# A change to a kernel

A Trainium2 kernel in raw Bass. Each change is traced through the code before it is run; then its result is given, and at the end why.

## The inputs

From the reference program:

~~~python
kernel_name = 'mk_sandwich_d1_jaxref_r4_e6cff5'
~~~

The reference program's inputs, by name, type and shape:

~~~text
L0_attn_x: float32 [8, 2048, 256]
L0_attn_Wk: float32 [256, 256]
L0_attn_Wq: float32 [256, 256]
L0_attn_Wv: float32 [256, 256]
L0_attn_Wo: float32 [256, 256]
L0_attn_bo: float32 [256]
L0_ffn_W_r: float32 [256, 256]
L0_ffn_W_k: float32 [256, 256]
L0_ffn_W_v: float32 [256, 256]
L0_ffn_mu_r: float32 [256]
L0_ffn_mu_k: float32 [256]
~~~

## The kernel

This version passes the check below. Parts that the changes do not touch are left out, as marked.

~~~python
from contextlib import ExitStack
import concourse.bass as bass
from concourse import mybir
F32 = mybir.dt.float32
F16 = mybir.dt.float16
ALU = mybir.AluOpType
ACT = mybir.ActivationFunctionType
AX = mybir.AxisListType
P = 128
HALF = P // 2
def sandwich(nc, x, Wk, Wq, Wv, Wo, bo, W_r, W_k, W_v, mu_r, mu_k, out):
    B, L, A = x.shape
    H, HS, M, ITERS = 16, 16, 64, 6
    KB = A // P
    HB = H // KB
    PAIRS, PB = H // 2, H // 2 // KB
    CH = 512
    NC, NT = L // CH, CH // P
    DEN = L // M
    TM = P // DEN
    EPS = 1e-5
    QSCALE = HS ** -0.5
    assert HS * HB == P and M == HALF and NC == 4 and NT == 4
    ctx = ExitStack()
    with ctx:
        def sb(name, shape, dt=F32, c=ctx):
            return c.enter_context(nc.sbuf_tensor(name, shape, dt))
        def sem(name):
            return ctx.enter_context(nc.semaphore(name))
        bank = [ctx.enter_context(nc.psum_tensor(f"bank{i}", [P, 512], F32)) for i in range(2)]
# ... lines 31 to 43 stand in the diff
        eye15 = sb("eye15", [P, M], F16)
        eye13 = sb("eye13", [P, M], F16)
        WS = 16.0
        w16 = sb("w16", [P, 3, 2, KB, A], F16)
# ... lines 48 to 52 left out
        mu = sb("mu", [P, 2, KB])
        const_made = sem("const_made")
        weights_in = sem("weights_in")
# ... lines 56 to 64 stand in the diff
        ROWS = range(GR)
        NTL = NC * NT
        wq = sb("wq", [P, KB, A], c=part1)
# ... lines 68 to 84 left out
        X = [sb(f"X{s}", [P, PAIRS, M], c=part1) for s in ROWS]
# ... lines 86 to 134 left out
        part2 = ctx.enter_context(ExitStack())
        block = ctx.enter_context(nc.Block())
        part1.close()
# ... lines 138 to 145 stand in the diff
        q_stack = sb("q_stack", [P, PAIRS, P], F16, c=part2)
# ... lines 147 to 157 stand in the diff
        rr3 = sb("rr3", [P, PAIRS], c=part2)
        un = sb("un", [P, PAIRS, HS], c=part2)
        zt = sb("zt", [P, PAIRS, M], c=part2)
        wbd = sb("wbd", [P, PAIRS, 2, HS], c=part2)
        p1 = sb("p1", [P, PAIRS, CH], c=part2)
        oT = sb("oT", [P, KB, CH], c=part2)
        yy = sb("yy", [P, NT, A], c=part2)
        xres = sb("xres", [P, NT, A], c=part2)
        xm = [sb(f"xm{i}", [P, NT, A], c=part2) for i in range(3)]
# ... lines 167 to 175 left out
        def hold(eng):
            eng.sem_inc(held[eng.engine], 1)
        class Norm:
# ... lines 179 to 201 left out
            def root(self, act, g, c):
# ... lines 203 to 207 left out
                nc.scalar.activation(self.rstd[c % self.copies][:, :], self.ln[:, :], ACT.Exp,
                                     scale=-0.5).then_inc(self.rstd_made, 1)
# ... lines 210 to 220 left out
        setup2 = sem("setup2")
# ... lines 222 to 224 left out
        bank_drained = [sem(f"bank{i}_drained") for i in range(2)]
        wide_full = [sem(f"wide{i}_full") for i in range(2)]
        wide_drained = [sem(f"wide{i}_drained") for i in range(2)]
        acc_full = [sem(f"acc{i}_full") for i in range(2)]
        acc_drained = [sem(f"acc{i}_drained") for i in range(2)]
        x_hi = sem("x_hi")
        q_hi = sem("q_hi")
        k_hi = sem("k_hi")
# ... lines 233 to 246 stand in the diff
        xm_made = sem("xm_made")
        x2h_read = sem("x2h_read")
        carry = sem("carry")
        dx_made = sem("dx_made")
        xr_made = sem("xr_made")
        xk_made = sem("xk_made")
        sg_ln = sem("sg_ln")
        sg_made = sem("sg_made")
# ... lines 255 to 277 stand in the diff
                "V": (1, 0, 0), "D": (1, 0, 0), "E": (0, 2, 0), "H": (1, 0, 1), "O": (1, 0, 0), "N": (0, 0, 0),
                "XA": (0, 0, 0), "OA": (0, 0, 0), "NA": (0, 0, 0), "TA": (0, 0, 0), "GA": (0, 0, 0),
                "GB": (0, 0, 0), "GS": (0, 0, 0), "T": (1, 0, 0), "G1": (1, 0, 1), "G2": (1, 0, 0),
                ("G1", NC - 1): (2, 0, 0)}
        def gate_key_banks(at, c):
            u = at["G1", c]
            if c < NC - 1:
                return acc, acc_full, acc_drained, u.acc
            return bank, bank_full, bank_drained, u.bank + 1
# ... lines 287 to 297 left out
        def part2_program(eng, stage):
            at, _ = uses(PRO, (0, 0, 0))
            for key in PRO:
                if key[0] in stage:
                    stage[key[0]](at, 0, key[1])
            with eng.Fori(0, B - 1) as b:
                base = [p + b * n for p, n in zip(pro_n, body_n)]
                at, _ = uses(BODY, base)
                for key in BODY:
                    if key[0] in stage:
                        stage[key[0]](at, b + 1 if key[0] in NEXT else b, key[1])
            base = [p + (B - 1) * n for p, n in zip(pro_n, body_n)]
            at, _ = uses(LAST, base)
            for key in LAST:
                if key[0] in stage:
                    stage[key[0]](at, B - 1, key[1])
        @block.sync
        def _(sp):
# ... lines 316 to 338 left out
            sp.wait_ge(p_pe, len(pe_steps) * B // GR)
            sp.wait_ge(setup2, 8)
            def load_q(b):
                load_bd(q_bd, False, 0, b, q_bd_in)
                src = lm_dram[bass.ds(b, 1)].rearrange("a p (t w k m) -> p (a t) w k m", t=2, w=2, k=KB)
                for slot, t in enumerate((0, 1, 0)):
                    for h in range(HB):
                        q, j = h // 2, h % 2
                        r = slice(32 * slot + HS * j, 32 * slot + HS * (j + 1))
                        sp.dma_start(q_stack[r, q::PB, j * M:(j + 1) * M],
                                     src[h * HS:(h + 1) * HS, t, 0, :, :]).then_inc(q_stack_in, 16)
            def load_bd(dst, lo, key, b, done):
                n = 2 if lo else 1
                src = lm_dram[bass.ds(b, 1)].rearrange("a p (t w k m) -> p (a t) w k m", t=2, w=2, k=KB)
                for h in range(HB):
# ... lines 354 to 359 stand in the diff
                    hold(sp)
                src = x[bass.ds(b, 1), c * CH:(c + 1) * CH, :].rearrange("a (t p) n -> p (a t) n", p=P)
                sp.dma_start(xin[c % 2][:, :, :], src).then_inc(x_in[c % 2], 16)
            def stage_X(at, b, c):
                if c == 0:
                    if not isinstance(b, int):
                        sp.wait_ge(m3_max, b)
                        hold(sp)
                    load_bd(kA_bd, False, 1, b, kA_bd_in)
                    if isinstance(b, int):
                        load_q(b)
                if isinstance(b, int):
                    load_x(b, c)
# ... lines 373 to 378 stand in the diff
                hold(sp)
                for slot, src in enumerate((kh, kh, kl)):
                    for q in range(PB):
                        sp.dma_start(k_stack[32 * slot:32 * slot + 32, q::PB, c * CH:(c + 1) * CH],
                                     src[32 * q:32 * q + 32, :, :]).then_inc(k_stack_in, 16)
            def stage_F(at, b, c):
# ... lines 385 to 394 stand in the diff
                if not isinstance(b, int):
                    load_x(b + 1, 0)
                    load_x(b + 1, 1)
                    sp.wait_ge(q_bd_free, b + 1)
                    hold(sp)
                    load_q(b + 1)
            def stage_E(at, b, c):
                sp.wait_ge(xm_made, b * NC + c)
                hold(sp)
                src = x[bass.ds(b, 1), c * CH:(c + 1) * CH, :].rearrange("a (t p) n -> p (a t) n", p=P)
                sp.dma_start(xres[:, :, :], src).then_inc(res_in[c % 2], 16)
            def stage_GA(at, b, c):
                sp.wait_ge(fin_made, b * NC + c + 1)
# ... lines 408 to 415 stand in the diff
        def _(pool):
            g = nc.gpsimd
            g.memset(ident[:, :], 0.0).then_inc(const_made, 1)
            g.memset(pool_w[:, :], 1.0 / DEN).then_inc(const_made, 1)
# ... lines 420 to 426 stand in the diff
            o = M - TM
            g.affine_select(out=pool_w[:, :], in_=pool_w[:, :], compare_op=ALU.is_ge, fill=0.0, base=DEN * o,
                            pattern=[[-DEN, 2 * M - TM]], channel_multiplier=1).then_inc(const_made, 1)
            pool.wait_ge(const_made, 8)
            g.affine_select(out=pool_w[:, :], in_=pool_w[:, :], compare_op=ALU.is_ge, fill=0.0,
                            base=DEN - 1 - DEN * o, pattern=[[DEN, 2 * M - TM]],
                            channel_multiplier=-1).then_inc(const_made, 1)
            g.affine_select(out=head_mask[:, :], in_=head_mask[:, :], compare_op=ALU.is_ge, fill=0.0, base=0,
                            pattern=[[-HS, HB]], channel_multiplier=1).then_inc(const_made, 1)
            pool.wait_ge(const_made, 10)
            g.affine_select(out=head_mask[:, :], in_=head_mask[:, :], compare_op=ALU.is_ge, fill=0.0,
                            base=HS - 1, pattern=[[HS, HB]], channel_multiplier=-1).then_inc(const_made, 1)
            op = ones_pair[:, :].rearrange("p (h d) -> p h d", h=2)
            g.affine_select(out=op, in_=op, compare_op=ALU.is_ge, fill=0.0, base=0,
                            pattern=[[-M, 2], [0, HS]], channel_multiplier=1).then_inc(const_made, 1)
# ... lines 442 to 450 stand in the diff
                for t in (XT_bd, ST_bd, ZT_bd):
                    g.memset(t[s][:, :, :, :], 0.0).then_inc(p_zero, 1)
            pool.wait_ge(p_pe, len(pe_steps) * B // GR)
            pool.wait_ge(p_dve, len(dve_steps) * B // GR)
            pool.wait_ge(lm_out, 16 * B)
# ... lines 456 to 470 stand in the diff
                pool.wait_ge(norm_y.applied, n + 1)
                pool.wait_ge(fin_made, b * NC + max(c - 2, 0))
                g.tensor_tensor(xm[c % 3][:, :, :], yy[:, :, :], xres[:, :, :],
                                ALU.add).then_inc(xm_made, 1)
            def stage_T(at, b, c):
                u, n = at["T", c].bank, b * NC + c
                pool.wait_ge(xk_made, n)
                pool.wait_ge(carry, n + 1)
                for k in range(KB):
                    pool.wait_ge(bank_drained[k], u + 1)
                g.tensor_tensor(xkT[:, :, :], x2T[:, :, 1:CH + 1], x2T[:, :, 0:CH],
                                ALU.subtract).then_inc(dx_made, 1)
            def stage_GA(at, b, c):
# ... lines 484 to 488 left out
        def _(act):
            sc = nc.scalar
# ... lines 491 to 498 left out
            with act.Fori(0, B // GR) as i:
# ... lines 500 to 553 left out
                for s in ROWS:
# ... lines 555 to 557 left out
                    act.dma_start(zt_dram[bass.ds(n, 1)].rearrange("a p n -> p (a n)"),
                                  X[s][:, :, :].rearrange("p a m -> p (a m)")).then_inc(zt_out, 16)
            act.wait_ge(p_pe, len(pe_steps) * B // GR)
            act.wait_ge(p_dve, len(dve_steps) * B // GR)
            act.wait_ge(lm_out, 16 * B)
            act.wait_ge(zt_out, 16 * B)
            def stage_X(at, b, c):
                if not (isinstance(b, int) and c < 2):
                    act.wait_ge(norm_x.applied, b * NC + c - 1)
                norm_x.root(act, b * NC + c, c)
            def stage_R(at, b, c):
                u = at["R", c].bank
                for k in range(KB):
# ... lines 571 to 581 stand in the diff
                    sc.activation(kh[:, k, :], acc[k][:, :], ACT.Copy, scale=1.0 / WS).then_inc(k_hi, 1)
                for j in range(2):
                    act.wait_ge(bank_full[j], u + 2)
                    sc.activation(vv[:, c * NT + 2 * j:c * NT + 2 * j + 2, :],
                                  bank[j][:, :].rearrange("p (t n) -> p t n", t=2), ACT.Copy, scale=1.0 / WS)\
                        .then_inc(bank_drained[j], 1)
            def stage_F(at, b, c):
                u = at["F", 0].wide
                for t in range(c * NT, (c + 1) * NT):
                    act.wait_ge(wide_full[t % 2], u + t // 2 + 1)
                    if t >= 2:
                        act.wait_ge(e3_read, b * (NC * NT - 1) + t - 1)
                    sc.activation(e3[t % 2][:, :], wide[t % 2][:, :], ACT.Exp).then_inc(wide_drained[t % 2], 1)
            def stage_W(at, b, c):
                a = at["W", 0].acc
                act.wait_ge(acc_full[0], a + 1)
                sc.activation(uT[:, :], acc[0][:, 0:KB * P], ACT.Copy).then_inc(acc_drained[0], 1)
                act.wait_ge(acc_full[1], a + 1)
                sc.activation(rs3[:, :], acc[1][:, 0:256], ACT.Copy).then_inc(acc_drained[1], 1)
            def stage_V(at, b, c):
                u = at["V", 0].bank
                for j in range(2):
                    r = slice(j * HALF, (j + 1) * HALF)
                    act.wait_ge(bank_full[j], u + 1)
                    act.wait_ge(setup2, 8)
                    sc.activation(wbd[r, :, j, :], bank[j][r, 0:PAIRS * HS].rearrange("p (a d) -> p a d", a=PAIRS),
# ... lines 608 to 625 stand in the diff
                    sc.activation(oT[:, k, :], bank[k][:, :], ACT.Ln).then_inc(bank_drained[k], 1)
                    act.wait_ge(bank_drained[k], u + 1)
                    sc.activation(oT[:, k, :], oT[:, k, :], ACT.Exp, scale=-1.0).then_inc(rc_made, 1)
# ... lines 629 to 632 left out
            def stage_T(at, b, c):
                u, n = at["T", c].bank, b * NC + c
                act.wait_ge(carry, n + 1)
                for k in range(KB):
                    act.wait_ge(bank_full[k], u + 1)
                    sc.activation(x2T[:, k, 1:CH + 1], bank[k][:, :], ACT.Copy).then_inc(bank_drained[k], 1)
            def stage_G1(at, b, c):
# ... lines 640 to 645 left out
                src, full, drained, a = gate_key_banks(at, c)
# ... lines 647 to 649 left out
            def stage_GB(at, b, c):
# ... lines 651 to 655 left out
                for j in range(2):
                    act.wait_ge(bank_drained[j], u + 1)
                sc.activation(sg[:, :, :], sg[:, :, :], ACT.Ln, bias=1.0).then_inc(sg_ln, 1)
                act.wait_ge(sg_ln, n + 1)
                sc.activation(sg[:, :, :], sg[:, :, :], ACT.Exp, scale=-1.0).then_inc(sg_made, 1)
            def stage_GA(at, b, c):
# ... lines 662 to 664 left out
            part2_program(act, {"X": stage_X, "GB": stage_GB, "R": stage_R, "A": stage_A, "V": stage_V,
                                "D": stage_D, "F": stage_F, "W": stage_W, "E": stage_E, "H": stage_H,
                                "OA": stage_OA, "NA": stage_NA, "T": stage_T, "G1": stage_G1, "GA": stage_GA})
        @block.vector
        def _(dve):
            v = nc.vector
            dve.wait_ge(const_made, NCONST)
# ... lines 672 to 677 stand in the diff
                dve.wait_ge(w16_hi, w + 1)
                v.scalar_tensor_tensor(out=w16[:, w, 1, :, :], in0=src[:, :, :], scalar=WS, in1=w16[:, w, 0, :, :],
                                       op0=ALU.mult, op1=ALU.subtract).then_inc(w16_lo, 1)
# ... lines 681 to 683 left out
            with dve.Fori(0, B // GR) as i:
# ... lines 685 to 797 left out
            dve.wait_ge(p_pe, len(pe_steps) * B // GR)
            dve.wait_ge(lm_out, 16 * B)
            dve.wait_ge(zt_out, 16 * B)
            def stage_X(at, b, c):
                dve.wait_ge(x_in[c % 2], 16 * (b * 2 + c // 2 + 1))
                norm_x.stats(dve, xin[c % 2], b * NC + c, c)
            def stage_XA(at, b, c):
                if not (isinstance(b, int) and c < 2):
                    dve.wait_ge(xhat_read, b * NC + c - 1)
                norm_x.apply(dve, xhat[c % 2], xin[c % 2], b * NC + c, c)
            def stage_R(at, b, c):
                for k in range(KB):
                    dve.wait_ge(x_hi, (b * NC + c) * KB + k + 1)
                    v.tensor_tensor(xT[:, 1, k, :], bank[k][:, :], xT[:, 0, k, :],
# ... lines 812 to 821 stand in the diff
                    v.scalar_tensor_tensor(out=kl[:, k, :], in0=acc[k][:, :], scalar=1.0 / WS, in1=kh[:, k, :],
                                           op0=ALU.mult, op1=ALU.subtract).then_inc(acc_drained[k], 1)
            def row_maxima(at, b, c, half):
                u = at[f"B{half + 1}", c]
                for j in (2 * half, 2 * half + 1):
                    dve.wait_ge(wide_full[j % 2], u.wide + 1)
                    v.tensor_reduce(m3[:, 2 * j:2 * j + 2, c], wide[j % 2][:, :].rearrange("p (a n) -> p a n", a=2),
                                    AX.X, ALU.max).then_inc(wide_drained[j % 2], 1)
            def token_maxima(at, b, c, half):
# ... lines 831 to 837 stand in the diff
                dve.wait_ge(wide_drained[1], u.wide)
                v.tensor_reduce(m3m[:, :], m3[:, :, :], AX.X, ALU.max).then_inc(m3_max, 1)
                dve.wait_ge(setup2, 8)
                for k in range(KB):
                    dve.wait_ge(bank_full[k], u.bank + 1)
                    v.tensor_scalar(q_stack[3 * 32:P, k * PB:(k + 1) * PB, :],
                                    bank[k][3 * 32:P, :].rearrange("p (a n) -> p a n", a=PB), -1.0, None,
                                    ALU.mult).then_inc(bank_drained[k], 1)
            def stage_W(at, b, c):
                u = at["W", 0].bank
                dve.wait_ge(bank_full[1], u + 1)
                v.reciprocal(rr3[:, :], bank[1][:, 0:PAIRS]).then_inc(bank_drained[1], 1)
                dve.wait_ge(bank_full[0], u + 1)
                dve.wait_ge(bank_drained[1], u + 1)
# ... lines 852 to 857 left out
            def stage_H(at, b, c):
                a, n = at["H", c].acc, b * NC + c
                for k in range(KB):
                    dve.wait_ge(acc_full[k], a + 1)
                    dve.wait_ge(rc_made, n * KB + k + 1)
                    v.tensor_tensor(oT[:, k, :], acc[k][:, :], oT[:, k, :], ALU.mult).then_inc(acc_drained[k], 1)
# ... lines 864 to 908 left out
            def stage_GA(at, b, c):
# ... lines 910 to 920 left out
        def _(pe):
            mm = nc.tensor.matmul
            tr = nc.tensor.transpose
# ... lines 924 to 1009 left out
                            pe.wait_ge(p_act, of(act_steps, i, "ZTbd", it, s))
                            product(pb[s][1], ZT_bd[s], ST_d[s]).then_inc(p_pe, 1)
                        product(pb[s][0], ST_bd[s], ZT_d[s]).then_inc(p_pe, 1)
# ... lines 1013 to 1018 stand in the diff
                pe.wait_ge(norm_x.applied, n + 1)
                for k in range(KB):
                    pe.wait_ge(bank_drained[k], u.bank)
                    for t in range(NT):
                        ins = tr(bank[k][:, t * P:(t + 1) * P], xhat[c % 2][:, t, k * P:(k + 1) * P], ident[:, :])
                    ins.then_inc(bank_full[k], 1)
            def stage_A(at, b, c):
                u = at["A", c]
                for o in range(KB):
                    pe.wait_ge(bank_drained[o], u.bank)
                for w, dst, drained, n, full in ((0, bank, bank_drained, u.bank, bank_full),
                                                 (1, acc, acc_drained, u.acc, acc_full)):
                    for o in range(KB):
                        pe.wait_ge(drained[o], n)
                        for i, (k, wt, xt) in enumerate(TERMS):
                            ins = mm(dst[o][:, :], w16[:, w, wt, k, o * P:(o + 1) * P], xT[:, xt, k, :],
                                     start=(i == 0), stop=(i == len(TERMS) - 1))
                            if w == 0 and o == 0 and i == 0:
                                ins.then_inc(xhat_read, 1)
                        ins.then_inc(full[o], 1)
                for j in range(2):
                    pe.wait_ge(bank_drained[j], u.bank + 1)
                    for t in range(2):
                        tok = slice((2 * j + t) * P, (2 * j + t + 1) * P)
                        for i, (k, wt, xt) in enumerate(TERMS):
                            ins = mm(bank[j][:, t * A:(t + 1) * A], xT[:, xt, k, tok], w16[:, 2, wt, k, :],
                                     start=(i == 0), stop=(i == len(TERMS) - 1))
                    ins.then_inc(bank_full[j], 1)
            def row_maxima(at, b, c, half):
                u, a0 = at[f"B{half + 1}", c], at["A", c]
                span = slice(c * CH, (c + 1) * CH)
                for k in range(KB):
                    pe.wait_ge(acc_drained[k], a0.acc + 1)
                if c == 0:
                    pe.wait_ge(q_bd_in, 16 * HB * (b + 1))
                for j in (2 * half, 2 * half + 1):
                    pe.wait_ge(wide_drained[j % 2], u.wide)
# ... lines 1056 to 1060 left out
                    ins.then_inc(wide_full[j % 2], 1)
            def token_maxima(at, b, c, half):
                u = at[f"C{half + 1}", c]
                for k in range(KB):
                    pe.wait_ge(bank_drained[k], at["A", c].bank + 1)
                if c == 0:
# ... lines 1067 to 1075 stand in the diff
                u = at["M", 0]
                for j in range(2):
                    pe.wait_ge(bank_drained[j], u.bank)
                    pe.wait_ge(wide_drained[j], u.wide)
                    pe.wait_ge(acc_drained[j], u.acc)
                pe.wait_ge(m3_max, b + 1)
                for k in range(KB):
                    for q in range(PB):
                        a = k * PB + q
                        ins = mm(bank[k][3 * 32:P, q * P:(q + 1) * P], m3m[:, a:a + 1].to_broadcast([P, 32]),
                                 ident[:, :], start=True, stop=True)
                    ins.then_inc(bank_full[k], 1)
            def stage_F(at, b, c):
# ... lines 1089 to 1112 left out
                for t in range(c * NT, (c + 1) * NT):
                    pe.wait_ge(wide_drained[t % 2], u.wide + t // 2)
                    tok = slice(t * P, (t + 1) * P)
# ... lines 1116 to 1123 left out
            def stage_W(at, b, c):
# ... lines 1125 to 1138 left out
            def stage_V(at, b, c):
                u, w = at["V", 0].bank, at["W", 0].bank + 1
                pe.wait_ge(zt_in, 16 * (b + 1))
                pe.wait_ge(bank_drained[0], w)
                for j in range(2):
                    pe.wait_ge(bank_drained[j], u)
                hold(pe)
                for j in range(2):
                    r = slice(j * HALF, (j + 1) * HALF)
                    for a in range(PAIRS):
                        ins = mm(bank[j][r, a * HS:(a + 1) * HS], zt[r, a, :], un[r, a, :], start=True, stop=True)
                    ins.then_inc(bank_full[j], 1)
            def stage_D(at, b, c):
                u = at["D", c]
# ... lines 1153 to 1185 stand in the diff
                        pe.wait_ge(bank_drained[k], u.bank)
                        pe.wait_ge(acc_drained[k], u.acc)
                    for a in (2 * j, 2 * j + 1):
                        r = slice(32 * (a % PB), 32 * (a % PB) + 32)
# ... lines 1190 to 1197 stand in the diff
                        s_.then_inc(bank_full[k], 1)
                        o_.then_inc(acc_full[k], 1)
            def stage_O(at, b, c):
                u, h = at["O", c].bank, at["H", c].acc
                for k in range(KB):
                    pe.wait_ge(acc_drained[k], h + 1)
                for j in range(2):
                    pe.wait_ge(bank_drained[j], u)
                    for t in range(2):
                        dst = bank[j][:, t * A:(t + 1) * A]
                        tok = slice((2 * j + t) * P, (2 * j + t + 1) * P)
# ... lines 1209 to 1219 left out
            def stage_G1(at, b, c):
                u, n = at["G1", c].bank, b * NC + c
                pe.wait_ge(xr_made, n + 1)
                for j in range(2):
                    pe.wait_ge(bank_drained[j], u)
                    for t in range(2):
                        tok = slice((2 * j + t) * P, (2 * j + t + 1) * P)
# ... lines 1227 to 1233 left out
                dst, full, drained, a = gate_key_banks(at, c)
# ... lines 1235 to 1240 left out
            def stage_G2(at, b, c):
                u, n = at["G2", c].bank, b * NC + c
                pe.wait_ge(ka_made, n + 1)
                for j in range(2):
                    pe.wait_ge(bank_drained[j], u)
                    for t in range(2):
                        tok = slice((2 * j + t) * P, (2 * j + t + 1) * P)
# ... lines 1248 to 1273 left out
~~~

## The check

Each version is built for the chip and then run in the instruction-level simulator with its race detector on. The run must end, and the outputs must be finite and agree with the reference within bounds. A version can fail by a data race, a semaphore race, a deadlock, NaN or inf, wrong values, a read of memory that it has not written, or a refusal by the build. The simulator fills memory that was never written with NaN and refuses most reads of bytes that still belong to an earlier tile.

## Change 1, to the kernel above

~~~diff
--- before.py
+++ after.py
@@ -31,13 +31,15 @@
         wide = [ctx.enter_context(nc.psum_tensor(f"wide{i}", [P, 1024], F32)) for i in range(2)]
         acc = [ctx.enter_context(nc.psum_tensor(f"acc{i}", [P, 512], F32)) for i in range(2)]
         lm_dram = nc.dram_tensor("landmarks", [B, P, 4 * KB * M], F16).ap()
+        q_dram = nc.dram_tensor("queries", [B, 2, A, L], F16).ap()
+        m_dram = nc.dram_tensor("maxima", [B, H, L], F16).ap()
         zt_dram = nc.dram_tensor("inverse", [B, P, PAIRS * M], F32).ap()
         ident = sb("ident", [P, P])
         pool_w = sb("pool_w", [P, 2 * M - TM])
         head_mask = sb("head_mask", [P, HB])
         ones_pair = sb("ones_pair", [P, 2 * HS])
         ones32 = sb("ones32", [P, 32])
-        neg_sel = sb("neg_sel", [P, PAIRS, P], F16)
+        kE_st = sb("kE_st", [P, PAIRS, P], F16)
         eye = sb("eye", [P, M])
         ident16 = sb("ident16", [P, P], F16)
         eye7 = sb("eye7", [P, M], F16)
@@ -56,9 +58,10 @@
         w16_hi = sem("w16_hi")
         w16_lo = sem("w16_lo")
         eyes_made = sem("eyes_made")
+        sel_made = sem("sel_made")
         wT_full = sem("wT_full")
         wT_drained = sem("wT_drained")
-        NCONST = 15
+        NCONST = 14
         NW = 7 + 1 + 2
         part1 = ctx.enter_context(ExitStack())
         GR = 4
@@ -138,8 +141,9 @@
         xin = [sb(f"xin{i}", [P, NT, A], c=part2) for i in range(2)]
         xhat = [sb(f"xhat{i}", [P, NT, A], c=part2) for i in range(2)]
         xT = sb("xT", [P, 2, KB, CH], F16, c=part2)
-        qh = sb("qh", [P, KB, L], F16, c=part2)
-        ql = sb("ql", [P, KB, L], F16, c=part2)
+        qh = [sb(f"qh{i}", [P, KB, CH], F16, c=part2) for i in range(2)]
+        ql = sb("ql", [P, KB, CH], F16, c=part2)
+        qE = [sb(f"qE{i}", [P, PAIRS, CH], F16, c=part2) for i in range(2)]
         kh = sb("kh", [P, KB, CH], F16, c=part2)
         kl = sb("kl", [P, KB, CH], F16, c=part2)
         k_stack = sb("k_stack", [P, PAIRS, L], F16, c=part2)
@@ -147,11 +151,10 @@
         vv = sb("vv", [P, L // P, A], c=part2)
         m3 = sb("m3", [P, PAIRS, NC], c=part2)
         m3m = sb("m3m", [P, PAIRS], c=part2)
-        m1 = sb("m1", [P, L // P, H], c=part2)
+        m1 = sb("m1", [P, 2, NT, H], c=part2)
         m1T = sb("m1T", [P, CH], F16, c=part2)
         q_bd = sb("q_bd", [P, 1, KB, HB, M], F16, c=part2)
         kA_bd = sb("kA_bd", [P, 1, KB, HB, M], F16, c=part2)
-        kE_bd = sb("kE_bd", [P, 2, KB, HB, M], F16, c=part2)
         e3 = [sb(f"e3{i}", [P, 2 * 512], c=part2) for i in range(2)]
         uT = sb("uT", [P, KB * P], c=part2)
         rs3 = sb("rs3", [P, 256], c=part2)
@@ -233,14 +236,19 @@
         m3_max = sem("m3_max")
         q_bd_in = sem("q_bd_in")
         kA_bd_in = sem("kA_bd_in")
-        kE_bd_in = sem("kE_bd_in")
+        kE_in = sem("kE_in")
+        qh_out = [sem(f"qh_out{i}") for i in range(2)]
+        ql_out = sem("ql_out")
+        m_out = sem("m_out")
+        qE_in = [sem(f"qE_in{i}") for i in range(2)]
+        qE_free = sem("qE_free")
         k_stack_in = sem("k_stack_in")
         q_stack_in = sem("q_stack_in")
         NKS = 3 * 4
+        NKE = 3 * HB
         zt_in = sem("zt_in")
         q_bd_free = sem("q_bd_free")
         zt_free = sem("zt_free")
-        k_bd_free = sem("k_bd_free")
         e3_read = sem("e3_read")
         rc_made = sem("rc_made")
         res_in = [sem(f"res_in{i}") for i in range(2)]
@@ -255,23 +263,28 @@
         ka_made = sem("ka_made")
         fin_made = sem("fin_made")
         fin_out = [sem(f"fin_out{i}") for i in range(2)]
-        NEXT = ("X", "XA", "R", "A", "B1", "B2", "C1", "C2", "M", "F")
-        PRO = [("X", 0), ("X", 1), ("XA", 0), ("R", 0), ("XA", 1), ("A", 0), ("X", 2), ("B1", 0), ("R", 1),
-               ("B2", 0), ("XA", 2), ("C1", 0), ("A", 1), ("C2", 0), ("X", 3), ("B1", 1), ("R", 2), ("B2", 1),
-               ("XA", 3), ("C1", 1), ("A", 2), ("C2", 1), ("B1", 2), ("R", 3), ("B2", 2), ("C1", 2), ("A", 3),
-               ("C2", 2), ("B1", 3), ("B2", 3), ("C1", 3), ("C2", 3), ("M", 0),
-               ("F", 0), ("F", 1), ("F", 2), ("F", 3)]
-        BODY = [("W", 0), ("D", 0), ("E", 0), ("V", 0), ("X", 0), ("H", 0), ("D", 1), ("O", 0), ("XA", 0),
-                ("E", 1), ("R", 0), ("OA", 0), ("N", 0), ("A", 0), ("X", 1), ("NA", 0), ("XA", 1), ("B1", 0),
-                ("H", 1), ("B2", 0), ("T", 0), ("D", 2), ("TA", 0), ("O", 1), ("R", 1), ("C1", 0), ("OA", 1),
-                ("G1", 0), ("C2", 0), ("E", 2), ("N", 1), ("X", 2), ("XA", 2), ("GB", 0), ("A", 1), ("NA", 1),
-                ("B1", 1), ("H", 2), ("B2", 1), ("T", 1), ("G2", 0), ("D", 3), ("TA", 1), ("O", 2), ("R", 2),
-                ("GS", 0), ("C1", 1), ("OA", 2), ("GA", 0), ("G1", 1), ("C2", 1), ("E", 3), ("N", 2), ("X", 3),
-                ("XA", 3), ("GB", 1), ("A", 2), ("NA", 2), ("B1", 2), ("H", 3), ("B2", 2), ("T", 2), ("G2", 1),
-                ("TA", 2), ("O", 3), ("R", 3), ("GS", 1), ("C1", 2), ("OA", 3), ("GA", 1), ("A", 3), ("C2", 2),
-                ("B1", 3), ("G1", 2), ("B2", 3), ("C1", 3), ("C2", 3), ("M", 0), ("GB", 2), ("N", 3),
-                ("NA", 3), ("F", 0), ("T", 3), ("G2", 2), ("GS", 2), ("F", 1), ("TA", 3), ("GA", 2), ("G1", 3),
-                ("F", 2), ("GB", 3), ("G2", 3), ("GS", 3), ("GA", 3), ("F", 3)]
+        NEXT = ("X", "XA", "R", "A", "B1", "B2", "C1", "C2", "D", "M", "F")
+        PRO = [("X", 0), ("X", 1), ("XA", 0), ("R", 0), ("XA", 1), ("A", 0)]
+        for i in range(NC):
+            PRO += [("B1", i)]
+            PRO += [("X", i + 2)] if i + 2 < NC else []
+            PRO += [("R", i + 1)] if i + 1 < NC else []
+            PRO += [("B2", i)]
+            PRO += [("XA", i + 2)] if i + 2 < NC else []
+            PRO += [("C1", i), ("C2", i), ("D", i)]
+            PRO += [("A", i + 1)] if i + 1 < NC else []
+        PRO += [("M", 0), ("F", 0), ("F", 1), ("F", 2), ("F", 3)]
+        BODY = [("W", 0), ("X", 0), ("E", 0), ("V", 0), ("XA", 0), ("R", 0), ("H", 0), ("X", 1), ("A", 0), ("B1", 0),
+                ("XA", 1), ("B2", 0), ("O", 0), ("C1", 0), ("OA", 0), ("C2", 0), ("N", 0), ("D", 0), ("NA", 0)]
+        for i in range(1, NC):
+            BODY += [("E", i), ("T", i - 1), ("R", i), ("TA", i - 1), ("H", i), ("A", i)]
+            BODY += [("X", i + 1)] if i + 1 < NC else []
+            BODY += [("B1", i), ("G1", i - 1)]
+            BODY += [("XA", i + 1)] if i + 1 < NC else []
+            BODY += [("B2", i), ("GB", i - 1), ("O", i), ("C1", i), ("OA", i), ("G2", i - 1), ("GS", i - 1), ("C2", i),
+                     ("N", i), ("D", i), ("GA", i - 1), ("NA", i)]
+        BODY += [("M", 0), ("F", 0), ("T", 3), ("F", 1), ("TA", 3), ("G1", 3), ("F", 2), ("GB", 3), ("G2", 3),
+                 ("GS", 3), ("GA", 3), ("F", 3)]
         LAST = [k for k in BODY if k[0] not in NEXT]
         USES = {"X": (0, 0, 0), "R": (1, 0, 0), "A": (2, 0, 1), "B1": (0, 1, 0), "B2": (0, 1, 0),
                 "C1": (0, 1, 0), "C2": (0, 1, 0), "M": (1, 0, 0), "F": (0, 2, 0), "W": (1, 0, 1),
@@ -354,6 +367,33 @@
                     r = slice(h * HS, (h + 1) * HS)
                     for t in range(n):
                         sp.dma_start(dst[r, t, :, h, :], src[r, t, key, :, :]).then_inc(done, 16)
+            def load_k(b):
+                src = lm_dram[bass.ds(b, 1)].rearrange("a p (t w k m) -> p (a t) w k m", t=2, w=2, k=KB)
+                for slot, t in enumerate((0, 0, 1)):
+                    for h in range(HB):
+                        q, j = h // 2, h % 2
+                        r = slice(32 * slot + HS * j, 32 * slot + HS * (j + 1))
+                        sp.dma_start(kE_st[r, q::PB, j * M:(j + 1) * M],
+                                     src[h * HS:(h + 1) * HS, t, 1, :, :]).then_inc(kE_in, 16)
+            def load_qE(b, c):
+                n = b * NC + c
+                sp.wait_ge(qh_out[c % 2], 16 * (b * 2 + c // 2 + 1))
+                hold(sp)
+                sp.wait_ge(ql_out, 16 * (n + 1))
+                hold(sp)
+                sp.wait_ge(m_out, 16 * (n + 1))
+                hold(sp)
+                if not (isinstance(n, int) and n < 2):
+                    sp.wait_ge(qE_free, n - 1)
+                    hold(sp)
+                span = slice(c * CH, (c + 1) * CH)
+                for slot, t in enumerate((0, 1, 0)):
+                    sp.dma_start(qE[c % 2][32 * slot:32 * slot + 32, :, :],
+                                 q_dram[bass.ds(b, 1), t, :, span].rearrange("a (q r) n -> r (a q) n", r=32))\
+                        .then_inc(qE_in[c % 2], 16)
+                sp.dma_start(qE[c % 2][3 * 32:3 * 32 + 2, :, :],
+                             m_dram[bass.ds(b, 1), :, span].rearrange("a (q j) n -> j (a q) n", j=2))\
+                    .then_inc(qE_in[c % 2], 16)
             def load_x(b, c):
                 if not (isinstance(b, int) and c < 2):
                     sp.wait_ge(norm_x.applied, b * NC + c - 1)
@@ -373,6 +413,33 @@
             def stage_XA(at, b, c):
                 if not isinstance(b, int) and c < 2:
                     load_x(b, c + 2)
+            def stage_A(at, b, c):
+                u, n = at["A", c].bank, b * NC + c
+                span = slice(c * CH, (c + 1) * CH)
+                sp.wait_ge(q_hi, KB * (n + 1))
+                hold(sp)
+                sp.dma_start(q_dram[bass.ds(b, 1), 0, :, span].rearrange("a (k p) n -> p (a k) n", p=P),
+                             qh[c % 2][:, :, :]).then_inc(qh_out[c % 2], 16)
+                for k in range(KB):
+                    sp.wait_ge(bank_drained[k], u + 1)
+                hold(sp)
+                sp.dma_start(q_dram[bass.ds(b, 1), 1, :, span].rearrange("a (k p) n -> p (a k) n", p=P),
+                             ql[:, :, :]).then_inc(ql_out, 16)
+            def stage_D(at, b, c):
+                for j in range(2):
+                    sp.wait_ge(bank_drained[j], at["D", c].bank + 1)
+                hold(sp)
+                sp.dma_start(m_dram[bass.ds(b, 1), :, c * CH:(c + 1) * CH].rearrange("a h n -> (a h) n"),
+                             m1T[0:H, :]).then_inc(m_out, 16)
+            def stage_M(at, b, c):
+                if isinstance(b, int):
+                    load_qE(0, 0)
+                    load_qE(0, 1)
+            def stage_H(at, b, c):
+                if c + 2 < NC:
+                    load_qE(b, c + 2)
+                elif not isinstance(b, int):
+                    load_qE(b + 1, c + 2 - NC)
             def stage_B1(at, b, c):
                 for k in range(KB):
                     sp.wait_ge(acc_drained[k], at["A", c].acc + 1)
@@ -385,10 +452,11 @@
                 if c:
                     return
                 if not isinstance(b, int):
-                    sp.wait_ge(k_bd_free, b)
+                    sp.wait_ge(qE_free, NC * b)
+                    hold(sp)
                     sp.wait_ge(zt_free, b)
                     hold(sp)
-                load_bd(kE_bd, True, 1, b, kE_bd_in)
+                load_k(b)
                 sp.dma_start(zt[:, :, :].rearrange("p a m -> p (a m)"),
                              zt_dram[bass.ds(b, 1)].rearrange("a p n -> p (a n)")).then_inc(zt_in, 16)
             def stage_W(at, b, c):
@@ -408,8 +476,8 @@
                 hold(sp)
                 dst = out[bass.ds(b, 1), c * CH:(c + 1) * CH, :].rearrange("a (t p) n -> p (a t) n", p=P)
                 sp.dma_start(dst, ob[c % 2][:, :, :]).then_inc(fin_out[c % 2], 16)
-            part2_program(sp, {"X": stage_X, "B1": stage_B1, "XA": stage_XA, "F": stage_F, "W": stage_W,
-                               "E": stage_E, "GA": stage_GA})
+            part2_program(sp, {"X": stage_X, "A": stage_A, "B1": stage_B1, "D": stage_D, "M": stage_M, "XA": stage_XA,
+                               "F": stage_F, "W": stage_W, "E": stage_E, "H": stage_H, "GA": stage_GA})
             for i in range(2):
                 sp.wait_ge(fin_out[i], 16 * B * NC // 2)
         @block.gpsimd
@@ -420,7 +488,7 @@
             g.memset(head_mask[:, :], 1.0).then_inc(const_made, 1)
             g.memset(ones_pair[:, :], 1.0).then_inc(const_made, 1)
             g.memset(ones32[:, :], 1.0).then_inc(const_made, 1)
-            g.memset(neg_sel[:, :, :], 0.0).then_inc(const_made, 1)
+            g.memset(kE_st[:, :, :], 0.0).then_inc(const_made, 1)
             pool.wait_ge(const_made, 6)
             g.affine_select(out=ident[:, :], in_=ident[:, :], compare_op=ALU.not_equal, fill=1.0, base=0,
                             pattern=[[-1, P]], channel_multiplier=1).then_inc(const_made, 1)
@@ -442,9 +510,6 @@
             pool.wait_ge(const_made, 12)
             g.affine_select(out=op, in_=op, compare_op=ALU.is_ge, fill=0.0, base=M - 1,
                             pattern=[[M, 2], [0, HS]], channel_multiplier=-1).then_inc(const_made, 1)
-            ns = neg_sel[:, :, :].rearrange("k p (j m) -> k p j m", j=2)
-            g.affine_select(out=ns, in_=ns, compare_op=ALU.not_equal, fill=-1.0, base=0,
-                            pattern=[[-2, PAIRS], [-1, 2], [0, M]], channel_multiplier=1).then_inc(const_made, 1)
             pool.wait_ge(const_made, 7)
             g.tensor_tensor(eye[:, :], ident[:, 0:M], ident[:, M:P], ALU.add).then_inc(const_made, 1)
             for s in ROWS:
@@ -456,15 +521,15 @@
             pool.wait_ge(zt_out, 16 * B)
             g.memset(q_bd[:, :, :, :, :], 0.0).then_inc(setup2, 1)
             g.memset(kA_bd[:, :, :, :, :], 0.0).then_inc(setup2, 1)
-            g.memset(kE_bd[:, :, :, :, :], 0.0).then_inc(setup2, 1)
             g.memset(wbd[:, :, :, :], 0.0).then_inc(setup2, 1)
             g.memset(q_stack[:, :, :], 0.0).then_inc(setup2, 1)
-            pool.wait_ge(setup2, 5)
+            for i in range(2):
+                pool.wait_ge(setup2, 4 + i)
+                g.memset(qE[i][3 * 32:P, :, :], 0.0).then_inc(setup2, 1)
+            pool.wait_ge(setup2, 6)
             g.memset(k_stack[3 * 32:P, :, :], 0.0).then_inc(setup2, 1)
-            pool.wait_ge(setup2, 6)
+            pool.wait_ge(setup2, 7)
             g.memset(k_stack[3 * 32:3 * 32 + 1, :, :], 1.0).then_inc(setup2, 1)
-            pool.wait_ge(setup2, 7)
-            g.memset(m1T[:, :], 0.0).then_inc(setup2, 1)
             def stage_OA(at, b, c):
                 n = b * NC + c
                 pool.wait_ge(res_in[c % 2], 16 * (b * 2 + c // 2 + 1))
@@ -571,11 +636,12 @@
                     act.wait_ge(bank_full[k], u + 1)
                     sc.activation(xT[:, 0, k, :], bank[k][:, :], ACT.Copy).then_inc(x_hi, 1)
             def stage_A(at, b, c):
-                u, a = at["A", c].bank, at["A", c].acc
-                span = slice(c * CH, (c + 1) * CH)
+                u, a, n = at["A", c].bank, at["A", c].acc, b * NC + c
+                if not (isinstance(n, int) and n < 2):
+                    act.wait_ge(qh_out[c % 2], 16 * (b * 2 + c // 2))
                 for k in range(KB):
                     act.wait_ge(bank_full[k], u + 1)
-                    sc.activation(qh[:, k, span], bank[k][:, :], ACT.Copy, scale=QSCALE / WS).then_inc(q_hi, 1)
+                    sc.activation(qh[c % 2][:, k, :], bank[k][:, :], ACT.Copy, scale=QSCALE / WS).then_inc(q_hi, 1)
                 act.wait_ge(k_stack_in, 16 * NKS * (b * NC + c))
                 for k in range(KB):
                     act.wait_ge(acc_full[k], a + 1)
@@ -608,18 +674,22 @@
                                   ACT.Copy).then_inc(bank_drained[j], 1)
             def stage_D(at, b, c):
                 u = at["D", c]
+                act.wait_ge(m_out, 16 * (b * NC + c))
                 for j in range(2):
                     act.wait_ge(bank_full[j], u.bank + 1)
                     sc.activation(m1T[0:H, j * 256:(j + 1) * 256], bank[j][0:H, 0:256],
                                   ACT.Copy).then_inc(bank_drained[j], 1)
             def stage_E(at, b, c):
+                exponentials(at, c, (0, 1))
+            def exponentials(at, c, which):
                 u = at["E", c]
-                for j in range(PAIRS // 2):
+                for j in which:
                     act.wait_ge(wide_full[j % 2], u.wide + j // 2 + 1)
                     sc.activation(p1[:, 2 * j:2 * j + 2, :], wide[j % 2][:, :].rearrange("p (a n) -> p a n", a=2),
                                   ACT.Exp).then_inc(wide_drained[j % 2], 1)
             def stage_H(at, b, c):
                 u, n = at["H", c].bank, b * NC + c
+                exponentials(at, c, (2, 3))
                 for k in range(KB):
                     act.wait_ge(bank_full[k], u + 1)
                     act.wait_ge(acc_drained[k], at["H", c].acc)
@@ -672,6 +742,9 @@
             v.tensor_copy(ident16[:, :], ident[:, :]).then_inc(eyes_made, 1)
             for dst, scale in ((eye7, -7.0 * SS), (eye15, 15.0 * SS * SS), (eye13, 13.0 * SS * SS)):
                 v.tensor_scalar(dst[:, :], eye[:, :], scale, None, ALU.mult).then_inc(eyes_made, 1)
+            v.tensor_scalar(kE_st[3 * 32:P, :, :].rearrange("p a (j m) -> p a j m", j=2),
+                            ident[3 * 32:P, 3 * 32:3 * 32 + 2].unsqueeze(1).unsqueeze(3).to_broadcast([32, PAIRS, 2, M]),
+                            -1.0, None, ALU.mult).then_inc(sel_made, 1)
             dve.wait_ge(eyes_made, 4)
             full = [P, PAIRS, M]
             for w, src in enumerate((wq, wk, wv)):
@@ -812,10 +885,10 @@
                                     ALU.subtract).then_inc(bank_drained[k], 1)
             def stage_A(at, b, c):
                 u, n = at["A", c], b * NC + c
-                span = slice(c * CH, (c + 1) * CH)
+                dve.wait_ge(ql_out, 16 * n)
                 for k in range(KB):
                     dve.wait_ge(q_hi, n * KB + k + 1)
-                    v.scalar_tensor_tensor(out=ql[:, k, span], in0=bank[k][:, :], scalar=QSCALE / WS, in1=qh[:, k, span],
+                    v.scalar_tensor_tensor(out=ql[:, k, :], in0=bank[k][:, :], scalar=QSCALE / WS, in1=qh[c % 2][:, k, :],
                                            op0=ALU.mult, op1=ALU.subtract).then_inc(bank_drained[k], 1)
                 for k in range(KB):
                     dve.wait_ge(k_hi, n * KB + k + 1)
@@ -831,7 +904,7 @@
                 u = at[f"C{half + 1}", c]
                 for t in (2 * half, 2 * half + 1):
                     dve.wait_ge(wide_full[t % 2], u.wide + 1)
-                    v.tensor_reduce(m1[:, c * NT + t, :], wide[t % 2][:, :].rearrange("p (h m) -> p h m", h=H),
+                    v.tensor_reduce(m1[:, c % 2, t, :], wide[t % 2][:, :].rearrange("p (h m) -> p h m", h=H),
                                     AX.X, ALU.max).then_inc(wide_drained[t % 2], 1)
             def stage_M(at, b, c):
                 u = at["M", 0]
@@ -1013,6 +1086,7 @@
             pe.wait_ge(p_act, len(act_steps) * B // GR)
             pe.wait_ge(p_dve, len(dve_steps) * B // GR)
             pe.wait_ge(w16_lo, 3)
+            pe.wait_ge(sel_made, 1)
             TERMS = [(k, wt, xt) for k in range(KB) for wt, xt in ((0, 0), (0, 1), (1, 0))]
             def stage_R(at, b, c):
                 u, n = at["R", c], b * NC + c
@@ -1067,9 +1141,9 @@
                     pe.wait_ge(kA_bd_in, 16 * HB * (b + 1))
                 for t in (2 * half, 2 * half + 1):
                     pe.wait_ge(wide_drained[t % 2], u.wide)
-                    tok = slice(c * CH + t * P, c * CH + (t + 1) * P)
+                    tok = slice(t * P, (t + 1) * P)
                     for k in range(KB):
-                        ins = mm(wide[t % 2][:, k * 512:(k + 1) * 512], qh[:, k, tok],
+                        ins = mm(wide[t % 2][:, k * 512:(k + 1) * 512], qh[c % 2][:, k, tok],
                                  kA_bd[:, 0, k, :, :].rearrange("p h m -> p (h m)"), start=True, stop=True)
                     ins.then_inc(wide_full[t % 2], 1)
             def stage_M(at, b, c):
@@ -1153,33 +1227,29 @@
                 for j in range(2):
                     pe.wait_ge(bank_drained[j], u.bank)
                     for t in range(2):
-                        ins = tr(bank[j][0:H, t * P:(t + 1) * P], m1[:, c * NT + 2 * j + t, :], ident[:, :])
+                        pe.wait_ge(wide_drained[t], at[f"C{j + 1}", c].wide + 1)
+                        ins = tr(bank[j][0:H, t * P:(t + 1) * P], m1[:, c % 2, 2 * j + t, :], ident[:, :])
                     ins.then_inc(bank_full[j], 1)
+            def scores(at, c, j):
+                pe.wait_ge(wide_drained[j % 2], at["E", c].wide + j // 2)
+                for i2 in range(2):
+                    ins = mm(wide[j % 2][:, i2 * CH:(i2 + 1) * CH], kE_st[:, 2 * j + i2, :], qE[c % 2][:, 2 * j + i2, :],
+                             start=True, stop=True)
+                ins.then_inc(wide_full[j % 2], 1)
             def stage_E(at, b, c):
-                u = at["E", c]
                 if c == 0:
-                    pe.wait_ge(kE_bd_in, 16 * 2 * HB * (b + 1))
-                for j in range(2):
-                    pe.wait_ge(bank_drained[j], at["D", c].bank + 1)
-                span = slice(c * CH, (c + 1) * CH)
-                for j in range(PAIRS // 2):
-                    pe.wait_ge(wide_drained[j % 2], u.wide + j // 2)
-                    for i2 in range(2):
-                        a = 2 * j + i2
-                        k, q = a // PB, a % PB
-                        dst = wide[j % 2][:, i2 * CH:(i2 + 1) * CH]
-                        kb = [kE_bd[:, e, k, 2 * q:2 * q + 2, :].rearrange("p h m -> p (h m)") for e in range(2)]
-                        mm(dst, neg_sel[:, a, :], m1T[:, :], start=True, stop=False)
-                        mm(dst, kb[0], qh[:, k, span], start=False, stop=False)
-                        mm(dst, kb[0], ql[:, k, span], start=False, stop=False)
-                        ins = mm(dst, kb[1], qh[:, k, span], start=False, stop=True)
-                    ins.then_inc(wide_full[j % 2], 1)
+                    pe.wait_ge(kE_in, 16 * NKE * (b + 1))
+                pe.wait_ge(qE_in[c % 2], 64 * (b * 2 + c // 2 + 1))
+                scores(at, c, 0)
+                scores(at, c, 1)
             def stage_H(at, b, c):
                 u, e = at["H", c], at["E", c].wide
                 if c == 0:
                     for j in range(2):
                         pe.wait_ge(bank_drained[j], at["V", 0].bank + 1)
                 for j in range(PAIRS // 2):
+                    if j < 2:
+                        scores(at, c, j + 2)
                     pe.wait_ge(wide_drained[j % 2], e + j // 2 + 1)
                     k = 2 * j // PB
                     if j % 2 == 0:
@@ -1190,8 +1260,8 @@
                         s_ = mm(bank[k][r, :], ones_pair[:, :], p1[:, a, :], start=True, stop=True)
                         if a == 0 and c == 0:
                             s_.then_inc(zt_free, 1)
-                        if a == 0 and c == NC - 1:
-                            s_.then_inc(k_bd_free, 1)
+                        if a == 2:
+                            s_.then_inc(qE_free, 1)
                         o_ = mm(acc[k][r, :], wbd[:, a, :, :].rearrange("p h d -> p (h d)"), p1[:, a, :], start=True,
                                 stop=True)
                     if j % 2 == 1:
~~~

### Trace

1. Hunks in order.
   - DRAM `q_dram` [B,2,A,L] and `m_dram` [B,H,L] are added. `neg_sel` becomes `kE_st`, same size.
   - `sel_made` is added and `NCONST` goes 15 to 14.
   - `qh` becomes two chunk buffers, `ql` one chunk, `qE` two [P,8,512] buffers. `m1` shrinks to two chunks. `kE_bd` goes.
   - Semaphores `kE_in`, `qh_out`, `ql_out`, `m_out`, `qE_in`, `qE_free` replace `kE_bd_in` and `k_bd_free`.
   - `NEXT` gains D; `PRO` and `BODY` are reordered.
   - SP gains `load_k`, `load_qE` and stages A, D, M, H; F loads `kE_st`.
   - Pool memsets are renumbered. ACT: A, D and a split E/H. DVE: the selector write, `ql`, `m1`. PE: C reads `qh[c % 2]`, D gains waits, E/H use `scores`.

2. Constant counts. Six memsets give `const_made` 6. The selects give 7 (ident), 8 and 9 (pool_w), 10 and 11 (head_mask), 12 and 13 (ones_pair). `eye` gives 14 = `NCONST`. For `setup2`: q_bd, kA_bd, wbd, q_stack give 4, the two `qE` give 5 and 6, `k_stack` 7, its ones row 8. The waits for 8 are met.

3. Selector. DVE waits for `NCONST`, then writes `kE_st[96:128]` from `ident[96:128, 96:98]`, broadcast as [32,8,2,64]. Row 96 becomes -1 for j=0, row 97 becomes -1 for j=1, rows 98 to 127 become 0. Input and output both start at partition 96. The memset is covered by `const_made`, the PE read by `pe.wait_ge(sel_made, 1)`. The SP DMAs touch rows 0 to 95 only.

4. Does the stacked product equal the old one? `kE_st` slots use t = 0,0,1 (hi, hi, lo) and `qE` slots use 0,1,0 (hi, lo, hi), so kh·qh + kh·ql + kl·qh, as before. For pair a, `(q r) n -> r (a q) n` with r=32 gives channel 32a+r. `load_k` puts head h at rows 16j of pair h//2, with `q::PB` stepping 4 for k, so a = 4k+q. These agree. Off-diagonal blocks keep the memset zero. `(q j)` places head 2a+j in row 96+j, multiplied by -1 on its own 64 columns. The maxima are fp16 in both versions.

5. Unwritten bytes. `qE` rows 0 to 95 and 96 to 97 are filled by DMA. Rows 98 to 127 are memset before SP passes `setup2` 8. `m1T` loses its memset, but the DMA reads only `m1T[0:H, :]`, which ACT writes in full (two halves of 256).

6. `qh` reuse. ACT A(n) waits `qh_out[c % 2] >= 16*(2b + c//2)`: n=0,1 skip, n=2 waits 16, the first chunk of b=1 waits 32. The PE reads in C1/C2(n-2) come before PE A(n) in both lists, and ACT waits `bank_full` from A(n). The Trainium skill's TensorE page says matmuls complete in program order, so that increment covers the reads. PE C(n) waits `bank_drained` A+1, which DVE increments after `q_hi`. DVE's own read of `qh` is drained before PE A(n+1).

7. `ql` and `m1T`. DVE A(n) waits `ql_out` 16n; ACT D(n) waits `m_out` 16n. SP sends `ql` only after `bank_drained[k] >= u+1` on both k. It sends `m1T` after D's bank+1 on both j. One transfer per semaphore is in flight, so partial counts cannot satisfy a wait early. `qh_out` has one per parity because ACT waits for the earlier one.

8. `m1` has two halves. DVE C(n) overwrites the half read by D(n-2). It waits `wide_full` from PE C(n), issued after D(n-2). PE D newly waits `wide_drained[t] >= C{j+1}.wide + 1`, and t=0,1 are the reductions that write `2*j+t`.

9. `load_qE` schedule. PRO M loads chunks 0 and 1. H(0) loads 2 and waits `qE_free` >= 4b+1. H(1) loads 3 with 4b+2. H(2) loads (b+1,0) with n=4b+4, so 4b+3. H(3) loads (b+1,1) with 4b+4. Could the H(2) load wait for something later? It needs D(b+1,0), in the first block of BODY; H(3) needs D(b+1,1), in block i=1. Both are earlier. LAST skips H(2) and H(3) loads because b is an int. No cycle arises: PE's H does not need SP's H of the same chunk, only loads issued earlier.

10. `qE_free` fires on `s_` at a=2, in trip j=1, after `scores(at, c, 3)` was issued. All score reads of `qE` and `kE_st` therefore precede it. It has one increment per H, and a=3 carries `bank_full`, so no instruction gets both. `load_k` waits `qE_free >= NC*b`, which covers every H of the previous image, replacing `k_bd_free`. `qE_in` receives four DMAs, 64 per use, matching `64*(2b + c//2 + 1)`; `kE_in` gets 24 DMAs, matching `NKE`. DRAM reads follow the full counts of `qh_out`, `ql_out` and `m_out`.

11. Split E/H. E takes two uses of each `wide`; `scores` 2 and 3 now run in H. Between E(i) and H(i) stand T, R and TA, or V, XA and R; none takes `wide`. Score 2 waits wide+1 (exponential 0), score 3 the same on the other. ACT's H runs exponentials 2 and 3 before its `bank_full` wait, so PE is not starved. ACT's new `p1` writes wait for scores issued after the last H's reads.

12. Reordering. T, TA, G1, GB, G2, GS, GA of i-1 keep their relative order and finish before the next T. OA(3) needs GA(0) through `fin_made`, and GA(0) is in block i=1. E(i) follows OA(i-1); NA(i) follows T(i-1). X(0) of the next image waits M's `m3_max`. R(i) follows A(i-1) on PE, so `xT` is free. D in `NEXT` and in PRO keeps 4B uses. Several stage bodies of N, OA, T and G are left out, so their inner waits cannot be read.

13. Space. Removed: 8192+8192 (`qh`, `ql`), 4096 (`kE_bd`), 512 (`m1`) = 20992 bytes. Added: 4096+2048+16384 = 22528. Growth is 1536 bytes per partition; the full total cannot be formed from the printed lines.

14. Operands. The score matmul is 128×128 by 512 in fp16 into one bank per half of `wide`. Pool's memset at partition 96 matches `k_stack`'s form. DMAs have three dims with a contiguous last one.

15. Weighing. No fault follows from the printed lines. The riskiest access is the `qE`/`kE_st` overwrite against late scores, closed by `if a == 2: s_.then_inc(qE_free, 1)` with the wait for `n - 1` or `NC * b`. Left over are the hidden stage bodies under the new order and 1.5 KiB of growth. The forecast is that the version passes.

Verdict before the run: it passes the check (chance of passing: 80 in 100).

### Result

The version passed the check. It also gave the right result on a Trainium2 chip.

## Why change 1 passed

A near version failed with a semaphore race:

~~~text
SemaphoreRace: SP (I-275) increments semaphore 167:q_out from 96 to 112 and is not ordered after DVE (I-4415)'s wait for it >= 96, which can be met by SP (I-249) (incremented it to 80), SP (I-253) (incremented it to 96) and also by SP (I-253) (incremented it to 96) and this update: on hardware the wait may pass after either.
~~~

From that version to this one:

~~~diff
--- before.py
+++ after.py
@@ -238,5 +238,6 @@
         kA_bd_in = sem("kA_bd_in")
         kE_in = sem("kE_in")
-        q_out = sem("q_out")
+        qh_out = [sem(f"qh_out{i}") for i in range(2)]
+        ql_out = sem("ql_out")
         m_out = sem("m_out")
         qE_in = [sem(f"qE_in{i}") for i in range(2)]
@@ -377,5 +378,7 @@
             def load_qE(b, c):
                 n = b * NC + c
-                sp.wait_ge(q_out, 32 * (n + 1))
+                sp.wait_ge(qh_out[c % 2], 16 * (b * 2 + c // 2 + 1))
+                hold(sp)
+                sp.wait_ge(ql_out, 16 * (n + 1))
                 hold(sp)
                 sp.wait_ge(m_out, 16 * (n + 1))
@@ -417,10 +420,10 @@
                 hold(sp)
                 sp.dma_start(q_dram[bass.ds(b, 1), 0, :, span].rearrange("a (k p) n -> p (a k) n", p=P),
-                             qh[c % 2][:, :, :]).then_inc(q_out, 16)
+                             qh[c % 2][:, :, :]).then_inc(qh_out[c % 2], 16)
                 for k in range(KB):
                     sp.wait_ge(bank_drained[k], u + 1)
                 hold(sp)
                 sp.dma_start(q_dram[bass.ds(b, 1), 1, :, span].rearrange("a (k p) n -> p (a k) n", p=P),
-                             ql[:, :, :]).then_inc(q_out, 16)
+                             ql[:, :, :]).then_inc(ql_out, 16)
             def stage_D(at, b, c):
                 for j in range(2):
@@ -636,5 +639,5 @@
                 u, a, n = at["A", c].bank, at["A", c].acc, b * NC + c
                 if not (isinstance(n, int) and n < 2):
-                    act.wait_ge(q_out, 32 * (n - 1))
+                    act.wait_ge(qh_out[c % 2], 16 * (b * 2 + c // 2))
                 for k in range(KB):
                     act.wait_ge(bank_full[k], u + 1)
@@ -883,5 +886,5 @@
             def stage_A(at, b, c):
                 u, n = at["A", c], b * NC + c
-                dve.wait_ge(q_out, 32 * n)
+                dve.wait_ge(ql_out, 16 * n)
                 for k in range(KB):
                     dve.wait_ge(q_hi, n * KB + k + 1)
~~~

The easiest place to break is the reuse of the single `ql` buffer. DVE overwrites it for chunk n while the DMA of chunk n-1 to `q_dram` may still be reading it. `dve.wait_ge(ql_out, 16 * n)` holds DVE back. It is sound because `ql_out` counts only the `ql` transfers: the next one is issued after `bank_drained[k] >= u + 1`, which DVE increments after that wait.

The near version counted both transfers of a chunk on `q_out`. At chunk 3 DVE waited for 96. I-249 brought the count to 80 and I-253 to 96, likely the `qh` and `ql` transfers of chunk 2. I-275, to 112, is likely the `qh` transfer of chunk 3. SP issues that one after `q_hi`, which needs ACT only; ACT waited for just `32 * (n - 1)` = 64. So its increment was ordered neither after DVE's wait nor after the increments to 96 that the wait counts.

The rule is in the message, and the Trainium skill's DMA page gives the reason: a DMA adds its 16 in parts, so two in flight on one semaphore can fill a count before the first has landed. `qh_out` is kept per parity because chunk n's transfer follows ACT's wait for chunk n-2's, while chunk n-1's may still be in flight.

The trace in hindsight. The forecast was right. Step 7 decided it: "One transfer per semaphore is in flight, so partial counts cannot satisfy a wait early", with the per-parity reason for `qh_out`. The near message shows that this was a real risk; step 15 named another place, the `qE`/`kE_st` overwrite, as the riskiest.

Step 14 is false in "DMAs have three dims": the store from `m1T[0:H, :]` to `"a h n -> (a h) n"` has two.

Step 12 rested partly on left-out bodies of N, OA, T and G, and step 13 could form only the growth, recounted as 22528 - 20992 = 1536 bytes. The pass settles both doubts for this version: the reordered stages ran without a race or deadlock, and the kernel fitted. The right result on the chip is a separate run.

To carry over. When a change sends buffers to DRAM through several DMAs, check for each wait on a completion semaphore that every DMA increment which the wait does not count is ordered after that wait or after the increments that it counts; where one buffer's transfer can run ahead of both, give the buffers separate semaphores or order that transfer after one of the two.
